# A change to a kernel

A Trainium2 kernel in raw Bass. Each change is traced through the code before it is run; then its result is given, and at the end why.

## The inputs

From the reference program:

~~~python
kernel_name = 'mk_lm_tower_d1_tok_ids4096_r4_5703ee'
_drawn_inputs = setup_inputs
def setup_inputs(seed: int=0):
    np.random.seed(seed)
    _w = jnp.asarray
    def _rec_inputs():
        import jax
        import jax.numpy as jnp
        _rk = jax.random.key(seed)
        x = jax.random.randint(jax.random.fold_in(_rk, 1), (4, 512), 0, 50399, jnp.int32)
        return x
    x = _rec_inputs()
    def _L0_tok_setup():
        import jax, jax.numpy as jnp
        import numpy as np
        SHARDS = 8
        VOCAB = 12600
        VS = VOCAB // SHARDS
        D = 1024
        SEQ = 512
        B = 4
        key = jax.random.key(seed)
        k1, k2, k3 = jax.random.split(key, 3)
        x = jax.random.randint(k1, (B, SEQ), 0, VOCAB, dtype=jnp.int32)
        kernel = jax.random.normal(k2, (SHARDS, VS, D), jnp.float32) * (1.0 / np.sqrt(VOCAB))
        bias = jnp.zeros((D,), jnp.float32)
        pos_emb = jax.random.normal(k3, (SEQ, D), jnp.float32) * 0.02
        return {'x': x, 'kernel': kernel, 'bias': bias, 'pos_emb': pos_emb}
    _L0_tok_all = _L0_tok_setup()
    _L0_tok_in = {k: v for k, v in _L0_tok_all.items() if k in ('kernel', 'bias', 'pos_emb')}
    del _L0_tok_all
    def _L0_attn_setup():
        import jax, jax.numpy as jnp
        import numpy as np
        B, S, EMB = (2, 512, 1024)
        NHEADS, KVHEADS, HEAD_D = (32, 8, 128)
        SPLITS = (NHEADS * HEAD_D, KVHEADS * HEAD_D, KVHEADS * HEAD_D)
        key = jax.random.key(seed)
        k1, k2, k3 = jax.random.split(key, 3)
        q = jax.random.normal(k1, (B, S, EMB), dtype=jnp.float32)
        w_qkv = jax.random.normal(k2, (sum(SPLITS), EMB), dtype=jnp.float32) * 0.02
        w_dense = jax.random.normal(k3, (EMB, NHEADS * HEAD_D), dtype=jnp.float32) * 0.02
        return {'q': q, 'w_qkv': w_qkv, 'w_dense': w_dense}
    _L0_attn_all = _L0_attn_setup()
    _L0_attn_in = {k: v for k, v in _L0_attn_all.items() if k in ('w_qkv', 'w_dense')}
    del _L0_attn_all
    def _L0_ffn_setup():
        import jax, jax.numpy as jnp
        import numpy as np
        B, L, H, Dh, M = (4, 512, 16, 64, 256)
        D = H * Dh
        key = jax.random.key(seed)
        kx, ku, kd, kp = jax.random.split(key, 4)
        x = jax.random.normal(kx, (B, L, D), dtype=jnp.float32)
        up = jax.random.normal(ku, (H, Dh, M), dtype=jnp.float32)
        down = jax.random.normal(kd, (H, M, Dh), dtype=jnp.float32)
        perm = jax.random.permutation(kp, D)
        return {'x': x, 'up': up, 'down': down, 'perm': perm}
    _L0_ffn_all = _L0_ffn_setup()
    _L0_ffn_in = {k: v for k, v in _L0_ffn_all.items() if k in ('up', 'down', 'perm')}
    del _L0_ffn_all
    return {'x': x, 'L0_tok_kernel': _L0_tok_in['kernel'], 'L0_tok_bias': _L0_tok_in['bias'], 'L0_tok_pos_emb': _L0_tok_in['pos_emb'], 'L0_attn_w_qkv': _L0_attn_in['w_qkv'], 'L0_attn_w_dense': _L0_attn_in['w_dense'], 'L0_ffn_up': _L0_ffn_in['up'], 'L0_ffn_down': _L0_ffn_in['down'], 'L0_ffn_perm': _L0_ffn_in['perm']}
def setup_inputs(seed=0):
    import zlib
    import numpy as np
    out = dict(_drawn_inputs(seed))
    spreads = {'L0_tok_bias': (0.0, 0.1)}
    factors = {'L0_tok_pos_emb': 3.367}
    for name, (base, spread) in spreads.items():
        noise = np.random.default_rng([zlib.crc32(name.encode()), seed]).standard_normal(out[name].shape)
        drawn = base * np.exp(spread * noise) if base else spread * noise
        out[name] = jnp.asarray(drawn.astype(out[name].dtype))
    for name, factor in factors.items():
        out[name] = (out[name] * factor).astype(out[name].dtype)
    return out
~~~

## The kernel

This version passes the check below. Parts that the changes do not touch are left out, as marked.

~~~python
from collections import namedtuple
from contextlib import ExitStack
import concourse.bass as bass
from concourse import mybir
F32 = mybir.dt.float32
F32R = mybir.dt.float32r
BF16 = mybir.dt.bfloat16
I32 = mybir.dt.int32
U32 = mybir.dt.uint32
ALU = mybir.AluOpType
ACT = mybir.ActivationFunctionType
P = 128
B, S, E = 4, 512, 1024
G, HQ, D = 8, 4, 128
KT = E // P
TT = S // P
SHARDS, VS = 8, 1575
VOCAB = SHARDS * VS
HEADS, DH, MH = 16, 64, 256
PAIRS = HEADS // 2
EDGE = 2 * (SHARDS - 1) + 1
SCALE = float(D) ** -0.5
EPS = 1e-5
LOWEST = -3.0e38
RAW, RW = 4, 11
P_OFF = [0, 128, 384, 768]
P_LEN = 1280
SC_AT = [(0, 0), (0, 256), (1, 0), (2, 0)]
PT_OFF = [0, 512, 896]
PT_LEN = 1152
Step = namedtuple("Step", "kind b g i")
FIRST = ("S0 N0 Q2 H0 H1 Ta0 H2 Tb0 S1 Q3 H3 N1 H4 H5 Ta1 H6 Tb1 S2 H7 Q0 N2 PV0 Ta2 Tb2 S3 PV1 K N3 Q1 Ta3 "
         "PV2 Tb3 V PV3 VT")
MID = ("S0 N0 Q2 D0 Ta0 D1 Tb0 S1 N1 Q3 D2 Ta1 D3 Tb1 S2 D4 D5 N2 D6 D7 PV0 Ta2 Q0 Tb2 S3 PV1 K N3 Q1 Ta3 "
       "PV2 Tb3 V PV3 VT")
STATS = ("S0 N0 Q2 D0 Ta0 D1 Tb0 S1 N1 Q3 D2 Ta1 D3 Tb1 S2 D4 D5 N2 D6 D7 Z0 PV0 Z1 Ta2 Z2 Q0 Z3 Tb2 S3 Z4 PV1 K "
# ... lines 37 to 39 left out
MLP = ("S0 N0 Q2 q D0 Ta0 f D1 Tb0 S1 N1 Q3 D2 Ta1 D3 Tb1 S2 p F D4 D5 N2 D6 r D7 u0 PV0 u1 "
       "Ta2 u2 Q0 u3 Tb2 S3 P PV1 o N3 K R Ta3 U0 PV2 U1 Tb3 U2 Q1 U3 V PV3 VT")
GATHER = ("S0 N0 Q2 q A D0 Ta0 D1 Tb0 S1 N1 Q3 G0 D2 Ta1 D3 Tb1 S2 G1 D4 D5 N2 D6 G2 D7 PV0 Ta2 Q0 Tb2 S3 PV1 G3 K N3 Q1 "
          "Ta3 PV2 Tb3 V PV3 VT")
EMBED = ("S0 N0 Q2 D0 B0 Ta0 D1 B1 Tb0 S1 N1 Q3 D2 B2 Ta1 D3 B3 Tb1 S2 D4 D5 N2 D6 D7 B4 PV0 B5 Ta2 Q0 B6 Tb2 S3 B7 "
         "PV1 K N3 Q1 Ta3 PV2 Tb3 V PV3 VT")
TURN = ("S0 N0 Q2 D0 Ta0 La D1 Tb0 S1 N1 Lb Q3 X0 Ta1 D2 X1 Tb1 S2 D3 D4 N2 X2 D5 X3 D6 X4 D7 X5 PV0 X6 Ta2 X7 Tb2 S3 "
        "PV1 Q0 N3 K Q1 Ta3 PV2 Tb3 V PV3 VT")
LAST = ("S0 N0 Q2 D0 Ta0 D1 Tb0 S1 N1 Q3 W D2 D3 Ta1 D4 Tb1 S2 D5 D6 N2 D7 PV0 Ta2 Tb2 S3 PV1 PV2 N3 Ta3 Tb3 PV3")
START = "A G0 G1 G2 G3 B0 B1 B2 B3 B4 B5 B6 B7 La Lb X0 X1 X2 X3 X4 X5 X6 X7 Q0 K Q1 V VT"
REST = "D0 D1 D2 D3 D4 Z0 Z1 D5 Z2 Z3 D6 D7 Z4 Z5 Z6 Z7 Y0 Y1"
def unit(order, b, g):
    n = 8 * b + g
    out = []
    for t in order.split():
        kind = t.rstrip("0123456789")
        i = int(t[len(kind):] or 0)
        pair = 2 * (g - 1)
        if kind in ("S", "N", "Ta", "Tb", "PV") or t in ("Q2", "Q3"):
            out.append(Step(kind, b, g, i))
        elif kind in ("Q", "K", "V", "VT"):
            out.append(Step(kind, (n + 1) // 8, (n + 1) % 8, i))
        elif kind == "D":
            out.append(Step(kind, (n - 1) // 8, (n - 1) % 8, i))
        elif kind == "H":
            out.append(Step(kind, b, 0, i))
        elif kind in ("A", "G", "B", "La", "Lb", "X"):
            out.append(Step(kind, b + 1, 0, i))
        elif kind in ("Z", "Y"):
            out.append(Step(kind, b - 1, 0, i))
        elif kind == "W":
            out.append(Step(kind, b, 0, 0))
        elif kind in ("f", "p", "r", "o"):
            out.append(Step(kind.upper(), b - 1, 0, pair))
        elif kind in ("F", "P", "R"):
            out.append(Step(kind, b - 1, 0, pair + 1))
        elif kind == "q":
            if pair > 0 and b > 0:
                out.append(Step("O", b - 1, 0, pair - 1))
        elif kind == "u":
            out.append(Step("U", b - 1, 0, 4 * pair + i))
        elif kind == "U":
            out.append(Step("U", b - 1, 0, 4 * (pair + 1) + i))
    return out
# ... lines 84 to 103 left out
STEPS = schedule()
JOBS = ("Q", "K", "V", "D", "H", "Z", "Y", "B", "X", "U", "O", "end U", "end O")
class Tally:
    def __init__(self):
        jobs = [s for s in STEPS if s.kind in JOBS]
        self.at = {s: n for n, s in enumerate(STEPS)}
        self.job = {s: n for n, s in enumerate(jobs)}
        self.qk = {s: n for n, s in enumerate(s for s in jobs if s.kind in ("Q", "K"))}
        self.tiles, self.tile, user = [], {}, []
# ... lines 113 to 130 left out
            self.tiles += own
            user += [s] * len(own)
        self.user, self.splits, place = user, {s: [] for s in STEPS}, 0
        for m in range(RW, len(self.tiles)):
            place = max(place, self.at[user[m - RW]])
            self.splits[STEPS[place]].append(m)
def tower_kernel(nc, x_cols, x_row, table, bias, pos, edge_cols, w_qkv, w_dense, w_up, w_down, perm_cols, out):
    scratch = nc.dram_tensor("h1_rows", [E, S], F32).ap()
    weights = {"qkv": w_qkv, "dense": w_dense, "up": w_up, "down": w_down}
    tally = Tally()
    job, splits, tiles = tally.job, tally.splits, tally.tiles
    NT = len(tiles)
    def bank(s):
        return job[s] % 2
    def full(s):
        return job[s] + 1
    def before(s):
        return job[s] // 2
    def head(s):
        return 4 * (8 * s.b + s.g) + s.i
    def turn_a(s):
        return 9 * (8 * s.b + s.g) + {"VT": 0, "Ta": 1 + 2 * s.i, "Tb": 2 + 2 * s.i}[s.kind]
    def turn_b(s):
        return 5 * (8 * s.b + s.g) + {"VT": 0, "Ta": 1 + s.i}[s.kind]
    ctx = ExitStack()
    with ctx:
        def sb(name, shape, dt, at=ctx):
            return at.enter_context(nc.sbuf_tensor(name, shape, dt))
        def ps(name, shape, dt=F32):
            return ctx.enter_context(nc.psum_tensor(name, shape, dt))
        def sem(name):
            return ctx.enter_context(nc.semaphore(name))
# ... lines 163 to 167 left out
        hacc = sb("hacc", [P, KT, S], F32)
# ... lines 169 to 186 left out
        prob = sb("prob", [P, P_LEN], F32)
# ... lines 188 to 196 left out
        ones = sb("ones", [P, P], F32)
        edges = sb("edges", [96, E], BF16)
        coef = sb("coef", [96, B * S], BF16)
        edge_consts = sb("edge_consts", [96, 3], F32)
        xi = sb("xi", [P, B * TT], I32)
        rows = sb("rows", [P, B * TT], I32)
        perm = sb("perm", [P, KT], I32)
        perm_out = sb("perm_out", [P, B, KT], I32)
        stats = sb("stats", [P, TT, 2, 6], F32)
        moments = sb("moments", [P, TT, 2], F32)
        var_eps = sb("var_eps", [P, TT], F32)
        inv_var = sb("inv_var", [P, TT], F32)
        rstd = sb("rstd", [P, TT], F32)
        shift = sb("shift", [P, TT], F32)
# ... lines 211 to 220 left out
            h_tok = sb("h_tok", [P, TT, E], F32, own)
            row_buf = sb("row_buf", [P, E], F32, own)
# ... lines 223 to 229 left out
        pv = ps("pv", [P, S])
        fb = ps("fb", [P, 2, S])
        const_in = sem("const_in")
        edge_in = sem("edge_in")
        edge_step = sem("edge_step")
        rows_ready = sem("rows_ready")
        zeroed = sem("zeroed")
        selected = sem("selected")
        pos_in = sem("pos_in")
        gathered = sem("gathered")
        h_step = sem("h_step")
        rstd_done = sem("rstd_done")
        row_ready = sem("row_ready")
        job_full = sem("job_full")
# ... lines 244 to 247 left out
        w_ready = sem("w_ready")
# ... lines 249 to 278 left out
        apart = sem("apart")
        end_weights = sem("end_weights")
        end_turned = [sem(f"end_turned{p}") for p in range(PAIRS)]
        end_centred = sem("end_centred")
        end_scaled = sem("end_scaled")
        def free(s):
            return bank_free[bank(s)], job[s] // 2 + 1
        block = ctx.enter_context(nc.Block())
        @block.sync
        def _(sp):
            def load(m):
                name, index = tiles[m]
                sp.dma_start(w_raw[:, m % RAW, :], weights[name][index]).then_inc(w_in[m % RAW], 16)
            sp.dma_start(xi[:, :], x_cols).then_inc(const_in, 16)
            sp.dma_start(perm[:, :], perm_cols).then_inc(const_in, 16)
            for part in range(3):
                at = slice(32 * part, 32 * part + 32)
                sp.dma_start(edge_consts[at, :], edge_cols).then_inc(const_in, 16)
                sp.dma_start(hacc[at, 0:4, :].rearrange("p a n -> p (a n)").bitcast(I32),
                             x_row.partition_broadcast(32)).then_inc(const_in, 16)
            for c in range(TT):
                sp.dma_start(h_tok[:, c, :], pos[c * P:(c + 1) * P, :]).then_inc(pos_in, 16)
            sp.wait_ge(zeroed, 1)
            shards = table.rearrange("(s v) e -> s v e", v=VS)
            n = SHARDS - 1
            for part in range(3):
                at = 32 * part
                sp.dma_start(row_buf[at:at + n, :], shards[0:n, VS - 1, :]).then_inc(edge_in, 16)
                sp.dma_start(row_buf[at + n:at + 2 * n, :], shards[1:SHARDS, 0, :]).then_inc(edge_in, 16)
                sp.dma_start(row_buf[at + 2 * n:at + EDGE, :], bias).then_inc(edge_in, 16)
            for m in range(RAW):
                load(m)
            for m in range(RW):
                sp.wait_ge(w_ready, m + 1)
                load(m + RAW)
            for s in STEPS:
                if s.kind == "A" and s.b > 0:
                    sp.wait_ge(job_full, full(Step("O", s.b - 2, 0, PAIRS - 1) if s.b > 1 else Step("H", 0, 0, 7)))
                    for c in range(TT):
                        sp.dma_start(h_tok[:, c, :], pos[c * P:(c + 1) * P, :]).then_inc(pos_in, 16)
                if s.kind == "D" and s.g == G - 1:
                    if s.i == 0 and s.b > 0:
                        sp.wait_ge(turned[0], 64 * s.b)
                        sp.wait_ge(turned[1], 64 * s.b)
                    sp.wait_ge(*free(s))
                    sp.dma_start(scratch[s.i * P:(s.i + 1) * P, :], hacc[:, s.i, :]).then_inc(stored, 16)
                if s.kind == "W":
                    sp.wait_ge(job_full, full(Step("Q", s.b, G - 1, HQ - 1)))
                    for p in range(PAIRS):
                        sp.dma_start(end_up[:, p, :], w_up[p]).then_inc(end_weights, 16)
                        sp.dma_start(end_down[:, p, :], w_down[p]).then_inc(end_weights, 16)
                for m in splits[s]:
                    if m + RAW < NT:
                        sp.wait_ge(w_ready, m + 1)
                        load(m + RAW)
        @block.tensor
        def _(pe):
            def product(dst, a_hi, a_lo, b_hi, b_lo, first, last):
                pe.matmul(dst, a_hi, b_hi, start=first, stop=False)
                pe.matmul(dst, a_hi, b_lo, start=False, stop=False)
                return pe.matmul(dst, a_lo, b_hi, start=False, stop=last)
# ... lines 340 to 353 left out
            def turn(at, c, t, j):
                return pe.transpose(tp[:, at, c:c + P], prob[:, P_OFF[t] + j * P:P_OFF[t] + (j + 1) * P], ident[:, :])
# ... lines 356 to 369 left out
            def start_job(s):
                if before(s) > 0:
                    pe.wait_ge(bank_free[bank(s)], before(s))
                return fb[:, bank(s), :]
            def four(dst, blocks):
                for j in range(4):
                    mm = pe.transpose(dst[:, j * P:(j + 1) * P], blocks(j), ident[:, :])
                mm.then_inc(job_full, 1)
            pe.wait_ge(zeroed, 4)
            pe.wait_ge(selected, 2)
            for s in STEPS:
# ... lines 381 to 437 left out
                elif s.kind == "Z":
                    half, c = s.i // 4, s.i % 4
                    if c == 0:
                        pe.wait_ge(*free(Step("D", s.b, G - 1, 4 * half + 3)))
                    four(start_job(s), lambda j: hacc[:, 4 * half + j, c * P:(c + 1) * P])
                elif s.kind == "Y":
                    pe.wait_ge(root_diag if s.i else mean_diag, s.b + 1)
                    dst = start_job(s)
                    pe.matmul(dst, ones[:, :], hp[:, 0, :] if s.i else y_raw[:, :], start=True, stop=True)\
                        .then_inc(job_full, 1)
                elif s.kind == "B":
                    c, half = s.i // 2, s.i % 2
                    if s.i == 0:
                        pe.wait_ge(edge_step, 9)
                    dst = start_job(s)
                    pe.matmul(dst, coef[:, s.b * S + c * P:s.b * S + (c + 1) * P], edges[:, half * S:(half + 1) * S],
                              start=True, stop=True).then_inc(job_full, 1)
                elif s.kind == "X":
                    c, half = s.i // 2, s.i % 2
                    if half == 0:
                        pe.wait_ge(row_ready, 4 * s.b + (c + 1))
                    four(start_job(s), lambda j: row_buf[:, (4 * half + j) * P:(4 * half + j + 1) * P])
                elif s.kind == "U":
                    p, w = s.i // 4, s.i % 4
                    m = tally.tile[s]
                    if w == 0:
                        pe.wait_ge(y_ready, PAIRS * s.b + p + 1)
                        pe.wait_ge(w_ready, m + 1)
                    dst = start_job(s)
                    cols = slice(w * P, (w + 1) * P)
                    product(dst, w_hi[:, m % RW, cols], w_lo[:, m % RW, cols], y_hi[:, :], y_lo[:, :], True, True)\
                        .then_inc(job_full, 1)
                elif s.kind == "end U":
                    p, w = s.i // 4, s.i % 4
# ... lines 472 to 484 left out
                elif s.kind == "O":
# ... lines 486 to 488 left out
                    for w in range(4):
# ... lines 490 to 492 left out
                        mm = product(dst, w_hi[:, m % RW, cols], w_lo[:, m % RW, cols], g_hi[:, w, :], g_lo[:, w, :],
                                     w == 0, w == 3)
                    mm.then_inc(job_full, 1)
        @block.scalar
        def _(act):
            copy = ACT.Copy
            def split(m):
                act.wait_ge(w_in[m % RAW], 16 * (m // RAW + 1))
                act.activation(w_hi[:, m % RW, :], w_raw[:, m % RAW, :], copy).then_inc(w_rounded, 1)
            def normalise_tokens(b, c):
                if c > 0:
                    act.wait_ge(job_full, full(Step("X", b, 0, 2 * c - 1)))
                act.activation(row_buf[:, :], h_tok[:, c, :], ACT.Identity,
                               scale=rstd[:, c:c + 1], bias=shift[:, c:c + 1]).then_inc(row_ready, 1)
            for m in range(RW):
                split(m)
            for s in STEPS:
                if s.kind == "S":
                    act.wait_ge(max_ready, head(s) + 1)
# ... lines 512 to 552 left out
                elif s.kind == "Y":
                    act.wait_ge(job_full, full(s))
                    act.activation((rstd2 if s.i else mean2)[:, :], fb[:, bank(s), :], copy)\
                       .then_inc(bank_free[bank(s)], 1)
                elif s.kind == "Z" and s.i == 7:
                    act.wait_ge(stat_step, 6 * s.b + 6)
                    act.activation(root2[:, :], inv_var2[:, :], ACT.Sqrt).then_inc(root_done, 1)
                elif s.kind == "La":
                    act.wait_ge(h_step, 15 * s.b + 14)
                    act.activation(rstd[:, :], inv_var[:, :], ACT.Sqrt).then_inc(rstd_done, 1)
                elif s.kind == "Lb":
                    act.wait_ge(h_step, 15 * s.b + 15)
                    normalise_tokens(s.b, 0)
                elif s.kind == "X":
                    c, half = s.i // 2, s.i % 2
                    act.wait_ge(job_full, full(s))
                    act.activation(xn_hi[:, 4 * half:4 * half + 4, c * P:(c + 1) * P],
                                   fb[:, bank(s), :].rearrange("p (j t) -> p j t", j=4), copy).then_inc(x_hi, 1)
                    if half == 1 and c + 1 < TT:
                        normalise_tokens(s.b, c + 1)
                elif s.kind == "P":
                    n = PAIRS * s.b + s.i
                    act.wait_ge(scaled, n + 1)
                    if n > 0:
                        act.wait_ge(job_full, full(Step("U", (n - 1) // PAIRS, 0, 4 * ((n - 1) % PAIRS) + 3)))
                    act.activation(y_hi[:, :], y_raw[:, :], copy).then_inc(y_rounded, 1)
                elif s.kind == "U":
                    p, w = s.i // 4, s.i % 4
                    n = 2 * (PAIRS * s.b + p)
                    act.wait_ge(job_full, full(s))
                    if n > 0 or w > 1:
                        act.wait_ge(g_low_dve if w % 2 else g_low_pool, n + w // 2)
# ... lines 585 to 589 left out
                elif s.kind == "end U":
                    p, w = s.i // 4, s.i % 4
                    if p > 1 and w == 0:
                        act.wait_ge(job_full, full(Step("end O", s.b, 0, p - 2)))
                    act.wait_ge(job_full, full(s))
                    act.activation(end_g[:, s.i % PAIRS, :], fb[:, bank(s), :], ACT.Gelu)\
                       .then_inc(bank_free[bank(s)], 1)
                for m in splits[s]:
                    act.wait_ge(job_full, full(tally.user[m - RW]))
                    split(m)
        @block.vector
        def _(dve):
            dve.memset(row_buf[:, :], 0.0).then_inc(zeroed, 1)
            for t, value in ((mask[:, :], 0.0), (ident[:, :], 0.0), (ones[:, :], 1.0)):
                dve.memset(t, value).then_inc(zeroed, 1)
            dve.memset(pt3_hi[:, :, :].bitcast(F32), 0.0).then_inc(zeroed, 1)
            dve.memset(pt3_lo[:, :, :].bitcast(F32), 0.0).then_inc(pv_free, 1)
            dve.wait_ge(const_in, 128)
            dve.tensor_scalar(rows[:, :], xi[:, :], 0, VOCAB - 1, ALU.max, ALU.min).then_inc(rows_ready, 1)
            steps = [0]
            def step(ins):
                ins.then_inc(edge_step, 1)
                steps[0] += 1
                dve.wait_ge(edge_step, steps[0])
            dve.wait_ge(edge_in, 144)
            edge_rows = row_buf[0:96, :]
            step(dve.tensor_scalar(edge_rows, edge_rows, edge_consts[:, 2:3], None, ALU.mult))
            step(dve.tensor_copy(edges[:, :], edge_rows))
            step(dve.tensor_tensor(edge_rows, edge_rows, edges[:, :], ALU.subtract))
            step(dve.tensor_copy(edges[32:64, :], row_buf[32:64, :]))
            step(dve.tensor_copy(edges[64:96, :], row_buf[64:96, :]))
            step(dve.tensor_tensor(row_buf[64:96, :], row_buf[64:96, :], edges[64:96, :], ALU.subtract))
            step(dve.tensor_copy(edges[64:96, :], row_buf[64:96, :]))
            step(dve.tensor_scalar(coef[:, :], hacc[0:96, 0:4, :].rearrange("p a n -> p (a n)").bitcast(I32),
                                   edge_consts[:, 0:1], edge_consts[:, 1:2], ALU.mult, ALU.is_ge))
            for b in range(B):
                ins = dve.tensor_scalar(perm_out[:, b, :], perm[:, :], b * E, None, ALU.add)
            step(ins)
            dve.wait_ge(selected, 2)
            for s in STEPS:
                if s.kind == "S":
# ... lines 631 to 659 left out
                elif s.kind == "Tb":
                    r = s.i % 2
                    dve.wait_ge(tpa_hi, turn_a(s) + 1)
                    dve.tensor_tensor(pt_lo[:, r, 896:PT_LEN], tp[:, 0, 0:256], pt_hi[:, r, 896:PT_LEN],
                                      ALU.subtract).then_inc(tpa_free, 1)
                elif s.kind == "PV":
                    dve.wait_ge(at_rounded, head(s) + 1)
                    dve.tensor_tensor(at_lo[:, s.i, :], pv[:, :], at_hi[:, s.i, :], ALU.subtract).then_inc(pv_free, 1)
                elif s.kind in ("Q", "K"):
                    hi, lo = (k_hi[:, :], k_lo[:, :]) if s.kind == "K" else (q_hi[:, s.i % 2, :], q_lo[:, s.i % 2, :])
                    dve.wait_ge(split_hi, tally.qk[s] + 1)
                    dve.tensor_tensor(lo, fb[:, bank(s), :], hi, ALU.subtract).then_inc(bank_free[bank(s)], 1)
                elif s.kind == "VT":
                    dve.wait_ge(tpa_hi, turn_a(s) + 1)
                    dve.tensor_tensor(v_lo[:, 0:2, :], tp[:, 0, 0:256].rearrange("p (j d) -> p j d", j=2),
                                      v_hi[:, 0:2, :], ALU.subtract).then_inc(tpa_free, 1)
                    dve.wait_ge(tpb_hi, turn_b(s) + 1)
                    dve.tensor_tensor(v_lo[:, 2:4, :], tp[:, 1, 0:256].rearrange("p (j d) -> p j d", j=2),
                                      v_hi[:, 2:4, :], ALU.subtract).then_inc(tpb_free, 1)
                elif s.kind == "D":
                    if s.g == 0 and s.i % 4 == 0:
                        dve.wait_ge(*free(Step("H", s.b, 0, s.i + 3)))
                    dve.wait_ge(job_full, full(s))
                    dve.tensor_tensor(hacc[:, s.i, :], hacc[:, s.i, :], fb[:, bank(s), :], ALU.add)\
                       .then_inc(bank_free[bank(s)], 1)
                elif s.kind == "Z":
# ... lines 686 to 688 left out
                    if s.i == 7:
# ... lines 690 to 704 left out
                        for n in range(TT):
                            ins = dve.tensor_scalar(hp[:, 0, n * P:(n + 1) * P], ident[:, :], root2[:, n:n + 1], None,
                                                    ALU.mult)
                        ins.then_inc(root_diag, 1)
                elif s.kind == "B":
                    c, half = s.i // 2, s.i % 2
                    at = h_tok[:, c, half * S:(half + 1) * S]
                    if s.i == 0:
                        dve.wait_ge(gathered, 64 * s.b + 64)
                    dve.wait_ge(job_full, full(s))
                    dve.tensor_tensor(at, at, fb[:, bank(s), :], ALU.add).then_inc(bank_free[bank(s)], 1)
                    dve.wait_ge(*free(s))
                    dve.bn_stats(stats[:, c, half, :], at).then_inc(h_step, 1)
                    if half == 1:
                        dve.wait_ge(h_step, 15 * s.b + (3 * c + 2))
                        dve.sem_inc(apart, 1)
                        dve.bn_aggr(moments[:, c, :], stats[:, c, :, :]).then_inc(h_step, 1)
                elif s.kind == "La":
                    dve.wait_ge(h_step, 15 * s.b + 12)
                    dve.tensor_scalar(var_eps[:, :], moments[:, :, 1], EPS, None, ALU.add).then_inc(h_step, 1)
                    dve.wait_ge(h_step, 15 * s.b + 13)
                    dve.reciprocal(inv_var[:, :], var_eps[:, :]).then_inc(h_step, 1)
                elif s.kind == "Lb":
                    dve.wait_ge(rstd_done, s.b + 1)
                    dve.scalar_tensor_tensor(out=shift[:, :], in0=moments[:, :, 0], scalar=-1.0, in1=rstd[:, :],
                                             op0=ALU.mult, op1=ALU.mult).then_inc(h_step, 1)
                elif s.kind == "X":
                    c, half = s.i // 2, s.i % 2
                    at = (slice(None), slice(4 * half, 4 * half + 4), slice(c * P, (c + 1) * P))
                    dve.wait_ge(x_hi, 8 * s.b + (s.i + 1))
                    dve.tensor_tensor(xn_lo[at], fb[:, bank(s), :].rearrange("p (j t) -> p j t", j=4),
                                      xn_hi[at], ALU.subtract).then_inc(bank_free[bank(s)], 1)
                elif s.kind == "P":
                    n = PAIRS * s.b + s.i
# ... lines 739 to 770 left out
        def _(pool):
# ... lines 772 to 774 left out
            pool.affine_select(out=ident[:, :], in_=ident[:, :], compare_op=ALU.not_equal, fill=1.0,
                               base=0, pattern=[[-1, P]], channel_multiplier=1).then_inc(selected, 1)
            def low(m):
                pool.wait_ge(w_rounded, m + 1)
                pool.tensor_tensor(w_lo[:, m % RW, :], w_raw[:, m % RAW, :], w_hi[:, m % RW, :], ALU.subtract)\
                    .then_inc(w_ready, 1)
            for s in STEPS:
                if s.kind == "G":
                    pool.wait_ge(rows_ready, 1)
                    pool.wait_ge(pos_in, 64 * s.b + 64)
                    pool.indirect_dma_start(
                        out=h_tok[:, s.i, :], out_offset=None, in_=table,
                        in_offset=bass.IndirectOffsetOnAxis(
                            ap=rows[:, TT * s.b + s.i:TT * s.b + s.i + 1].bitcast(U32), axis=0),
                        compute_op=ALU.add).then_inc(gathered, 16)
                    if s.b == 0 and s.i == TT - 1:
                        for m in range(RW):
                            low(m)
                elif s.kind == "end F":
                    if s.i == 0:
                        pool.wait_ge(stored, 128 * B)
                    pool.indirect_dma_start(
                        out=end_rows[:, s.i, :], out_offset=None, in_=scratch,
                        in_offset=bass.IndirectOffsetOnAxis(ap=perm[:, s.i:s.i + 1].bitcast(U32), axis=0))\
                        .then_inc(end_turned[s.i], 16)
                elif s.kind == "end O":
                    pool.wait_ge(*free(s))
                    pool.indirect_dma_start(
                        out=out, out_offset=bass.IndirectOffsetOnAxis(ap=perm_out[:, s.b, s.i:s.i + 1].bitcast(U32),
# ... lines 804 to 816 left out
                elif s.kind == "U" and s.i % 2 == 0:
                    w = s.i % 4
                    pool.wait_ge(g_rounded, 32 * s.b + s.i + 1)
                    pool.tensor_tensor(g_lo[:, w, :], g_raw[:, 0, :], g_hi[:, w, :], ALU.subtract)\
                        .then_inc(g_low_pool, 1)
                elif s.kind == "O":
                    n = PAIRS * s.b + s.i
                    pool.wait_ge(*free(s))
                    pool.wait_ge(edge_step, 9)
                    pool.indirect_dma_start(
                        out=out, out_offset=bass.IndirectOffsetOnAxis(ap=perm_out[:, s.b, s.i:s.i + 1].bitcast(U32),
                                                                      axis=0),
                        in_=hp[:, n % 2, :], in_offset=None).then_inc(scattered[n % 2], 16)
                for m in splits[s]:
                    low(m)
            pool.wait_ge(scattered[0], 16 * B * PAIRS // 2)
            pool.wait_ge(scattered[1], 16 * B * PAIRS // 2)
def kernel(x, L0_tok_kernel, L0_tok_bias, L0_tok_pos_emb, L0_attn_w_qkv, L0_attn_w_dense,
           L0_ffn_up, L0_ffn_down, L0_ffn_perm):
# ... lines 836 to 839 left out
    x_cols = x.reshape(B * TT, P).T
    x_row = x.reshape(1, B * S)
    table = np.asarray(L0_tok_kernel).reshape(VOCAB, E)
    edge_cols = np.zeros((32, 3), np.float32)
    edge_cols[:, 1], edge_cols[:, 2] = 1, 1
    n = SHARDS - 1
    for s in range(n):
        edge_cols[s, 0:2] = 1, (s + 1) * VS
        edge_cols[n + s, 0:2] = -1, 1 - (s + 1) * VS
    edge_cols[2 * n] = 0, 0, SHARDS
    w = np.asarray(L0_attn_w_qkv).reshape(G * (HQ + 2), D, KT, P).transpose(0, 2, 3, 1)
    order = []
    for g in range(G):
# ... lines 853 to 864 left out
    perm_cols = np.asarray(L0_ffn_perm).reshape(KT, P).T
# ... lines 866 to 873 left out
    args = [nc.dram_tensor(f"in_{name}", a.shape, mybir.dt.from_np(a.dtype), kind="ExternalInput").ap()
            for name, a in arrays.items()]
    out = nc.dram_tensor("out_rows", [B * E, S], F32, kind="ExternalOutput").ap()
# ... lines 877 to 881 left out
~~~

## The check

Each version is built for the chip and then run in the instruction-level simulator with its race detector on. The run must end, and the outputs must be finite and agree with the reference within bounds. A version can fail by a data race, a semaphore race, a deadlock, NaN or inf, wrong values, a read of memory that it has not written, or a refusal by the build. The simulator fills memory that was never written with NaN and refuses most reads of bytes that still belong to an earlier tile.

## Change 1, to the kernel above

~~~diff
--- before.py
+++ after.py
@@ -18,7 +18,7 @@
 VOCAB = SHARDS * VS
 HEADS, DH, MH = 16, 64, 256
 PAIRS = HEADS // 2
-EDGE = 2 * (SHARDS - 1) + 1
+EDGE = 2 * (SHARDS - 1) + SHARDS
 SCALE = float(D) ** -0.5
 EPS = 1e-5
 LOWEST = -3.0e38
@@ -43,10 +43,11 @@
           "Ta3 PV2 Tb3 V PV3 VT")
 EMBED = ("S0 N0 Q2 D0 B0 Ta0 D1 B1 Tb0 S1 N1 Q3 D2 B2 Ta1 D3 B3 Tb1 S2 D4 D5 N2 D6 D7 B4 PV0 B5 Ta2 Q0 B6 Tb2 S3 B7 "
          "PV1 K N3 Q1 Ta3 PV2 Tb3 V PV3 VT")
-TURN = ("S0 N0 Q2 D0 Ta0 La D1 Tb0 S1 N1 Lb Q3 X0 Ta1 D2 X1 Tb1 S2 D3 D4 N2 X2 D5 X3 D6 X4 D7 X5 PV0 X6 Ta2 X7 Tb2 S3 "
+TURN = ("S0 N0 Q2 D0 Ta0 La4 D1 Tb0 S1 N1 Lb4 Q3 X0 Ta1 D2 X1 Tb1 S2 D3 D4 N2 X2 D5 X3 D6 X4 D7 X5 PV0 X6 Ta2 X7 Tb2 S3 "
         "PV1 Q0 N3 K Q1 Ta3 PV2 Tb3 V PV3 VT")
 LAST = ("S0 N0 Q2 D0 Ta0 D1 Tb0 S1 N1 Q3 W D2 D3 Ta1 D4 Tb1 S2 D5 D6 N2 D7 PV0 Ta2 Tb2 S3 PV1 PV2 N3 Ta3 Tb3 PV3")
-START = "A G0 G1 G2 G3 B0 B1 B2 B3 B4 B5 B6 B7 La Lb X0 X1 X2 X3 X4 X5 X6 X7 Q0 K Q1 V VT"
+START = ("A G0 G1 G2 G3 B0 B1 La0 B2 Lb0 B3 La1 X0 X1 Lb1 B4 B5 La2 X2 X3 Lb2 B6 B7 La3 X4 X5 Lb3 X6 X7 Q0 K Q1 "
+         "V VT")
 REST = "D0 D1 D2 D3 D4 Z0 Z1 D5 Z2 Z3 D6 D7 Z4 Z5 Z6 Z7 Y0 Y1"
 def unit(order, b, g):
     n = 8 * b + g
@@ -131,9 +132,13 @@
             self.tiles += own
             user += [s] * len(own)
         self.user, self.splits, place = user, {s: [] for s in STEPS}, 0
+        for m in range(RW):
+            first = Step("X", 0, 0, min(m // 2 * 2 + 1, 7)) if m < 8 else Step("Q", 0, 0, 0)
+            self.splits[first].append(m)
         for m in range(RW, len(self.tiles)):
             place = max(place, self.at[user[m - RW]])
             self.splits[STEPS[place]].append(m)
+        self.la = {s: n for n, s in enumerate(s for s in STEPS if s.kind == "La")}
 def tower_kernel(nc, x_cols, x_row, table, bias, pos, edge_cols, w_qkv, w_dense, w_up, w_down, perm_cols, out):
     scratch = nc.dram_tensor("h1_rows", [E, S], F32).ap()
     weights = {"qkv": w_qkv, "dense": w_dense, "up": w_up, "down": w_down}
@@ -197,7 +202,7 @@
         ones = sb("ones", [P, P], F32)
         edges = sb("edges", [96, E], BF16)
         coef = sb("coef", [96, B * S], BF16)
-        edge_consts = sb("edge_consts", [96, 3], F32)
+        edge_consts = sb("edge_consts", [96, 2], F32)
         xi = sb("xi", [P, B * TT], I32)
         rows = sb("rows", [P, B * TT], I32)
         perm = sb("perm", [P, KT], I32)
@@ -230,14 +235,21 @@
         pv = ps("pv", [P, S])
         fb = ps("fb", [P, 2, S])
         const_in = sem("const_in")
+        xi_in = sem("xi_in")
+        x_row_in = sem("x_row_in")
         edge_in = sem("edge_in")
         edge_step = sem("edge_step")
         rows_ready = sem("rows_ready")
         zeroed = sem("zeroed")
         selected = sem("selected")
-        pos_in = sem("pos_in")
-        gathered = sem("gathered")
-        h_step = sem("h_step")
+        coef_rest = sem("coef_rest")
+        pos_in = [sem(f"pos_in{c}") for c in range(TT)]
+        gathered = [sem(f"gathered{c}") for c in range(TT)]
+        h_added = sem("h_added")
+        h_stats = sem("h_stats")
+        h_moments = sem("h_moments")
+        var_step = sem("var_step")
+        shift_done = sem("shift_done")
         rstd_done = sem("rstd_done")
         row_ready = sem("row_ready")
         job_full = sem("job_full")
@@ -281,6 +293,8 @@
         end_turned = [sem(f"end_turned{p}") for p in range(PAIRS)]
         end_centred = sem("end_centred")
         end_scaled = sem("end_scaled")
+        def normal(b, c):
+            return prob[:, 0:E] if b == 0 and c % 2 else row_buf[:, :]
         def free(s):
             return bank_free[bank(s)], job[s] // 2 + 1
         block = ctx.enter_context(nc.Block())
@@ -289,15 +303,17 @@
             def load(m):
                 name, index = tiles[m]
                 sp.dma_start(w_raw[:, m % RAW, :], weights[name][index]).then_inc(w_in[m % RAW], 16)
-            sp.dma_start(xi[:, :], x_cols).then_inc(const_in, 16)
-            sp.dma_start(perm[:, :], perm_cols).then_inc(const_in, 16)
+            def positions():
+                for c in range(TT):
+                    sp.dma_start(h_tok[:, c, :], pos[c * P:(c + 1) * P, :]).then_inc(pos_in[c], 16)
+            def token_row(at, t0, t1, done):
+                sp.dma_start(hacc[at, 0:4, :].rearrange("p a n -> p (a n)")[:, t0:t1].bitcast(I32),
+                             x_row[:, t0:t1].partition_broadcast(32)).then_inc(done, 16)
+            sp.dma_start(xi[:, :], x_cols).then_inc(xi_in, 16)
             for part in range(3):
                 at = slice(32 * part, 32 * part + 32)
                 sp.dma_start(edge_consts[at, :], edge_cols).then_inc(const_in, 16)
-                sp.dma_start(hacc[at, 0:4, :].rearrange("p a n -> p (a n)").bitcast(I32),
-                             x_row.partition_broadcast(32)).then_inc(const_in, 16)
-            for c in range(TT):
-                sp.dma_start(h_tok[:, c, :], pos[c * P:(c + 1) * P, :]).then_inc(pos_in, 16)
+                token_row(at, 0, S, const_in)
             sp.wait_ge(zeroed, 1)
             shards = table.rearrange("(s v) e -> s v e", v=VS)
             n = SHARDS - 1
@@ -305,17 +321,17 @@
                 at = 32 * part
                 sp.dma_start(row_buf[at:at + n, :], shards[0:n, VS - 1, :]).then_inc(edge_in, 16)
                 sp.dma_start(row_buf[at + n:at + 2 * n, :], shards[1:SHARDS, 0, :]).then_inc(edge_in, 16)
-                sp.dma_start(row_buf[at + 2 * n:at + EDGE, :], bias).then_inc(edge_in, 16)
+                sp.dma_start(row_buf[at + 2 * n:at + EDGE, :], bias.partition_broadcast(SHARDS)).then_inc(edge_in, 16)
+            positions()
             for m in range(RAW):
                 load(m)
-            for m in range(RW):
-                sp.wait_ge(w_ready, m + 1)
-                load(m + RAW)
+            sp.dma_start(perm[:, :], perm_cols).then_inc(x_row_in, 16)
+            for part in range(3):
+                token_row(slice(32 * part, 32 * part + 32), S, B * S, x_row_in)
             for s in STEPS:
                 if s.kind == "A" and s.b > 0:
                     sp.wait_ge(job_full, full(Step("O", s.b - 2, 0, PAIRS - 1) if s.b > 1 else Step("H", 0, 0, 7)))
-                    for c in range(TT):
-                        sp.dma_start(h_tok[:, c, :], pos[c * P:(c + 1) * P, :]).then_inc(pos_in, 16)
+                    positions()
                 if s.kind == "D" and s.g == G - 1:
                     if s.i == 0 and s.b > 0:
                         sp.wait_ge(turned[0], 64 * s.b)
@@ -447,8 +463,10 @@
                         .then_inc(job_full, 1)
                 elif s.kind == "B":
                     c, half = s.i // 2, s.i % 2
-                    if s.i == 0:
-                        pe.wait_ge(edge_step, 9)
+                    if s.b == 0 and s.i == 0:
+                        pe.wait_ge(edge_step, 7)
+                    if s.b == 1 and s.i == 0:
+                        pe.wait_ge(coef_rest, 1)
                     dst = start_job(s)
                     pe.matmul(dst, coef[:, s.b * S + c * P:s.b * S + (c + 1) * P], edges[:, half * S:(half + 1) * S],
                               start=True, stop=True).then_inc(job_full, 1)
@@ -456,7 +474,7 @@
                     c, half = s.i // 2, s.i % 2
                     if half == 0:
                         pe.wait_ge(row_ready, 4 * s.b + (c + 1))
-                    four(start_job(s), lambda j: row_buf[:, (4 * half + j) * P:(4 * half + j + 1) * P])
+                    four(start_job(s), lambda j: normal(s.b, c)[:, (4 * half + j) * P:(4 * half + j + 1) * P])
                 elif s.kind == "U":
                     p, w = s.i // 4, s.i % 4
                     m = tally.tile[s]
@@ -500,12 +518,12 @@
                 act.wait_ge(w_in[m % RAW], 16 * (m // RAW + 1))
                 act.activation(w_hi[:, m % RW, :], w_raw[:, m % RAW, :], copy).then_inc(w_rounded, 1)
             def normalise_tokens(b, c):
-                if c > 0:
+                if b > 0 and c > 0:
                     act.wait_ge(job_full, full(Step("X", b, 0, 2 * c - 1)))
-                act.activation(row_buf[:, :], h_tok[:, c, :], ACT.Identity,
+                elif c > 1:
+                    act.wait_ge(job_full, full(Step("X", b, 0, 2 * c - 3)))
+                act.activation(normal(b, c), h_tok[:, c, :], ACT.Identity,
                                scale=rstd[:, c:c + 1], bias=shift[:, c:c + 1]).then_inc(row_ready, 1)
-            for m in range(RW):
-                split(m)
             for s in STEPS:
                 if s.kind == "S":
                     act.wait_ge(max_ready, head(s) + 1)
@@ -558,17 +576,18 @@
                     act.wait_ge(stat_step, 6 * s.b + 6)
                     act.activation(root2[:, :], inv_var2[:, :], ACT.Sqrt).then_inc(root_done, 1)
                 elif s.kind == "La":
-                    act.wait_ge(h_step, 15 * s.b + 14)
-                    act.activation(rstd[:, :], inv_var[:, :], ACT.Sqrt).then_inc(rstd_done, 1)
+                    cs = slice(s.i, s.i + 1) if s.i < TT else slice(0, TT)
+                    act.wait_ge(var_step, 2 * tally.la[s] + 2)
+                    act.activation(rstd[:, cs], inv_var[:, cs], ACT.Sqrt).then_inc(rstd_done, 1)
                 elif s.kind == "Lb":
-                    act.wait_ge(h_step, 15 * s.b + 15)
-                    normalise_tokens(s.b, 0)
+                    act.wait_ge(shift_done, tally.la[Step("La", *s[1:])] + 1)
+                    normalise_tokens(s.b, s.i % TT)
                 elif s.kind == "X":
                     c, half = s.i // 2, s.i % 2
                     act.wait_ge(job_full, full(s))
                     act.activation(xn_hi[:, 4 * half:4 * half + 4, c * P:(c + 1) * P],
                                    fb[:, bank(s), :].rearrange("p (j t) -> p j t", j=4), copy).then_inc(x_hi, 1)
-                    if half == 1 and c + 1 < TT:
+                    if s.b > 0 and half == 1 and c + 1 < TT:
                         normalise_tokens(s.b, c + 1)
                 elif s.kind == "P":
                     n = PAIRS * s.b + s.i
@@ -595,7 +614,8 @@
                     act.activation(end_g[:, s.i % PAIRS, :], fb[:, bank(s), :], ACT.Gelu)\
                        .then_inc(bank_free[bank(s)], 1)
                 for m in splits[s]:
-                    act.wait_ge(job_full, full(tally.user[m - RW]))
+                    if m >= RW:
+                        act.wait_ge(job_full, full(tally.user[m - RW]))
                     split(m)
         @block.vector
         def _(dve):
@@ -604,27 +624,26 @@
                 dve.memset(t, value).then_inc(zeroed, 1)
             dve.memset(pt3_hi[:, :, :].bitcast(F32), 0.0).then_inc(zeroed, 1)
             dve.memset(pt3_lo[:, :, :].bitcast(F32), 0.0).then_inc(pv_free, 1)
-            dve.wait_ge(const_in, 128)
+            dve.wait_ge(xi_in, 16)
             dve.tensor_scalar(rows[:, :], xi[:, :], 0, VOCAB - 1, ALU.max, ALU.min).then_inc(rows_ready, 1)
+            def coefficients(t0, t1):
+                return dve.tensor_scalar(coef[:, t0:t1],
+                                         hacc[0:96, 0:4, :].rearrange("p a n -> p (a n)")[:, t0:t1].bitcast(I32),
+                                         edge_consts[:, 0:1], edge_consts[:, 1:2], ALU.mult, ALU.is_ge)
             steps = [0]
             def step(ins):
                 ins.then_inc(edge_step, 1)
                 steps[0] += 1
                 dve.wait_ge(edge_step, steps[0])
+            dve.wait_ge(const_in, 96)
+            step(coefficients(0, S))
             dve.wait_ge(edge_in, 144)
-            edge_rows = row_buf[0:96, :]
-            step(dve.tensor_scalar(edge_rows, edge_rows, edge_consts[:, 2:3], None, ALU.mult))
-            step(dve.tensor_copy(edges[:, :], edge_rows))
-            step(dve.tensor_tensor(edge_rows, edge_rows, edges[:, :], ALU.subtract))
+            step(dve.tensor_copy(edges[:, :], row_buf[0:96, :]))
+            step(dve.tensor_tensor(row_buf[0:96, :], row_buf[0:96, :], edges[:, :], ALU.subtract))
             step(dve.tensor_copy(edges[32:64, :], row_buf[32:64, :]))
             step(dve.tensor_copy(edges[64:96, :], row_buf[64:96, :]))
             step(dve.tensor_tensor(row_buf[64:96, :], row_buf[64:96, :], edges[64:96, :], ALU.subtract))
             step(dve.tensor_copy(edges[64:96, :], row_buf[64:96, :]))
-            step(dve.tensor_scalar(coef[:, :], hacc[0:96, 0:4, :].rearrange("p a n -> p (a n)").bitcast(I32),
-                                   edge_consts[:, 0:1], edge_consts[:, 1:2], ALU.mult, ALU.is_ge))
-            for b in range(B):
-                ins = dve.tensor_scalar(perm_out[:, b, :], perm[:, :], b * E, None, ALU.add)
-            step(ins)
             dve.wait_ge(selected, 2)
             for s in STEPS:
                 if s.kind == "S":
@@ -669,6 +688,12 @@
                     hi, lo = (k_hi[:, :], k_lo[:, :]) if s.kind == "K" else (q_hi[:, s.i % 2, :], q_lo[:, s.i % 2, :])
                     dve.wait_ge(split_hi, tally.qk[s] + 1)
                     dve.tensor_tensor(lo, fb[:, bank(s), :], hi, ALU.subtract).then_inc(bank_free[bank(s)], 1)
+                    if s == Step("K", 0, 0, 0):
+                        dve.wait_ge(x_row_in, 64)
+                        coefficients(S, B * S).then_inc(coef_rest, 1)
+                        for b in range(B):
+                            ins = dve.tensor_scalar(perm_out[:, b, :], perm[:, :], b * E, None, ALU.add)
+                        ins.then_inc(coef_rest, 1)
                 elif s.kind == "VT":
                     dve.wait_ge(tpa_hi, turn_a(s) + 1)
                     dve.tensor_tensor(v_lo[:, 0:2, :], tp[:, 0, 0:256].rearrange("p (j d) -> p j d", j=2),
@@ -709,25 +734,27 @@
                 elif s.kind == "B":
                     c, half = s.i // 2, s.i % 2
                     at = h_tok[:, c, half * S:(half + 1) * S]
-                    if s.i == 0:
-                        dve.wait_ge(gathered, 64 * s.b + 64)
+                    if half == 0:
+                        dve.wait_ge(gathered[c], 16 * s.b + 16)
                     dve.wait_ge(job_full, full(s))
                     dve.tensor_tensor(at, at, fb[:, bank(s), :], ALU.add).then_inc(bank_free[bank(s)], 1)
                     dve.wait_ge(*free(s))
-                    dve.bn_stats(stats[:, c, half, :], at).then_inc(h_step, 1)
+                    dve.bn_stats(stats[:, c, half, :], at).then_inc(h_stats, 1)
                     if half == 1:
-                        dve.wait_ge(h_step, 15 * s.b + (3 * c + 2))
-                        dve.sem_inc(apart, 1)
-                        dve.bn_aggr(moments[:, c, :], stats[:, c, :, :]).then_inc(h_step, 1)
+                        dve.wait_ge(h_stats, 8 * s.b + s.i + 1)
+                        dve.bn_aggr(moments[:, c, :], stats[:, c, :, :]).then_inc(h_moments, 1)
                 elif s.kind == "La":
-                    dve.wait_ge(h_step, 15 * s.b + 12)
-                    dve.tensor_scalar(var_eps[:, :], moments[:, :, 1], EPS, None, ALU.add).then_inc(h_step, 1)
-                    dve.wait_ge(h_step, 15 * s.b + 13)
-                    dve.reciprocal(inv_var[:, :], var_eps[:, :]).then_inc(h_step, 1)
+                    cs = slice(s.i, s.i + 1) if s.i < TT else slice(0, TT)
+                    n = 2 * tally.la[s]
+                    dve.wait_ge(h_moments, TT * s.b + min(s.i + 1, TT))
+                    dve.tensor_scalar(var_eps[:, cs], moments[:, cs, 1], EPS, None, ALU.add).then_inc(var_step, 1)
+                    dve.wait_ge(var_step, n + 1)
+                    dve.reciprocal(inv_var[:, cs], var_eps[:, cs]).then_inc(var_step, 1)
                 elif s.kind == "Lb":
-                    dve.wait_ge(rstd_done, s.b + 1)
-                    dve.scalar_tensor_tensor(out=shift[:, :], in0=moments[:, :, 0], scalar=-1.0, in1=rstd[:, :],
-                                             op0=ALU.mult, op1=ALU.mult).then_inc(h_step, 1)
+                    cs = slice(s.i, s.i + 1) if s.i < TT else slice(0, TT)
+                    dve.wait_ge(rstd_done, tally.la[Step("La", *s[1:])] + 1)
+                    dve.scalar_tensor_tensor(out=shift[:, cs], in0=moments[:, cs, 0], scalar=-1.0, in1=rstd[:, cs],
+                                             op0=ALU.mult, op1=ALU.mult).then_inc(shift_done, 1)
                 elif s.kind == "X":
                     c, half = s.i // 2, s.i % 2
                     at = (slice(None), slice(4 * half, 4 * half + 4), slice(c * P, (c + 1) * P))
@@ -781,15 +808,12 @@
             for s in STEPS:
                 if s.kind == "G":
                     pool.wait_ge(rows_ready, 1)
-                    pool.wait_ge(pos_in, 64 * s.b + 64)
+                    pool.wait_ge(pos_in[s.i], 16 * s.b + 16)
                     pool.indirect_dma_start(
                         out=h_tok[:, s.i, :], out_offset=None, in_=table,
                         in_offset=bass.IndirectOffsetOnAxis(
                             ap=rows[:, TT * s.b + s.i:TT * s.b + s.i + 1].bitcast(U32), axis=0),
-                        compute_op=ALU.add).then_inc(gathered, 16)
-                    if s.b == 0 and s.i == TT - 1:
-                        for m in range(RW):
-                            low(m)
+                        compute_op=ALU.add).then_inc(gathered[s.i], 16)
                 elif s.kind == "end F":
                     if s.i == 0:
                         pool.wait_ge(stored, 128 * B)
@@ -822,7 +846,7 @@
                 elif s.kind == "O":
                     n = PAIRS * s.b + s.i
                     pool.wait_ge(*free(s))
-                    pool.wait_ge(edge_step, 9)
+                    pool.wait_ge(coef_rest, 2)
                     pool.indirect_dma_start(
                         out=out, out_offset=bass.IndirectOffsetOnAxis(ap=perm_out[:, s.b, s.i:s.i + 1].bitcast(U32),
                                                                       axis=0),
@@ -840,13 +864,13 @@
     x_cols = x.reshape(B * TT, P).T
     x_row = x.reshape(1, B * S)
     table = np.asarray(L0_tok_kernel).reshape(VOCAB, E)
-    edge_cols = np.zeros((32, 3), np.float32)
-    edge_cols[:, 1], edge_cols[:, 2] = 1, 1
+    edge_cols = np.zeros((32, 2), np.float32)
+    edge_cols[:, 1] = 1
     n = SHARDS - 1
     for s in range(n):
-        edge_cols[s, 0:2] = 1, (s + 1) * VS
-        edge_cols[n + s, 0:2] = -1, 1 - (s + 1) * VS
-    edge_cols[2 * n] = 0, 0, SHARDS
+        edge_cols[s] = 1, (s + 1) * VS
+        edge_cols[n + s] = -1, 1 - (s + 1) * VS
+    edge_cols[2 * n:2 * n + SHARDS] = 0, 0
     w = np.asarray(L0_attn_w_qkv).reshape(G * (HQ + 2), D, KT, P).transpose(0, 2, 3, 1)
     order = []
     for g in range(G):
~~~

### Trace

1. The hunks in diff order.
 - `EDGE` goes from 15 to 22.
 - `TURN` uses La4 and Lb4. `START` interleaves B, La, Lb and X per token block.
 - The Tally places weight tiles 0..10 and adds the index `la`.
 - `edge_consts` has two columns.
 - Semaphores: `xi_in`, `x_row_in`, `coef_rest`, arrays `pos_in`/`gathered`, and `h_step` split into `h_added`, `h_stats`, `h_moments`, `var_step`, `shift_done`.
 - `normal` picks `prob` or `row_buf`.
 - SP: DMAs split and reordered, bias on eight rows, preload loop gone.
 - PE: B waits and X source.
 - ACT: first splits moved, La/Lb by column.
 - DVE: coefficients in two parts, scaling removed, B/La/Lb counters, `apart` increment gone.
 - Pool: per-block waits, early `low` loop gone, `coef_rest`.
 - Host: `edge_cols`.

2. Edge arithmetic. Row blocks start at 0, 32 and 64. With n=7, rows 0..6 and 7..13 hold shard edges, and rows 14..21 hold bias, within 32. Rows 22..31 keep the memset zero. Bias rows have constants 0,0, so `x*0 >= 0` gives 1: eight ones times bias replaces one row scaled by 8. Unused rows have 0,1, so 0>=1 gives 0. The other rows were multiplied by 1 before. The three-way bf16 split is unchanged, so the values agree.

3. The bias operand: `bias.partition_broadcast(SHARDS)` into `[8, E]`. `x_row`, of one row, is broadcast the same way to 32 partitions. The declaration of the bias array is left out; its earlier destination was one row. Nothing printed contradicts it.

4. Counts before B. `const_in` gets 3 x 2 x 16 = 96, and DVE waits 96. `xi_in` gets 16. `edge_in` gets 9 x 16 = 144. Steps are coefficients 1, copy 2, subtract 3, copies 4 and 5, subtract 6, copy 7. PE waits 7 for batch 0. It reads coef columns 0..511, written by step 1. The edge DMAs still follow `zeroed` 1, after the `row_buf` memset.

5. Is the remaining coef written before use, and is `hacc` intact? SP issues perm and three rows into `hacc` columns 512..2047, giving `x_row_in` 64 with no wait on any step. DVE waits 64 after K(0,0) and reads `[:, 512:2048]`, then increments `coef_rest` to 1, and perm_out brings 2. PE waits 1 at B of batch 1, and pool waits 2 at O. Could an H result overwrite `hacc` earlier? The writer of H is left out. Jobs 0..15 are B and X, then Q0=16, K=17, Q1=18, V=19, Q2=20, H0=21. Q2 on bank 0 needs `bank_free[0]` 10, which includes Q1 freed by DVE, later than the coefficient instruction in DVE's strict FIFO. PE issues H0 after Q2, so any write fed by H0 comes after the read. `end F` reads perm only after `stored`, itself behind DVE's D work.

6. Gather chain. SP fills block c and raises `pos_in[c]` to 16. Pool waits 16b+16 on its own block, then gathers with add, then `gathered[c]`. DVE waits 16b+16 when half is 0; half 1 follows. For batch 3 both are 64. Each semaphore has one DMA in flight; batch 1's positions follow H7's `job_full`, after all batch 0 blocks were gathered.

7. Statistics. In batch 0, i=1, `h_stats` is 2 and the wait is 2; in batch 3, i=7, it is 32. `h_moments` is 1 at La0, 4 at La3; La4 of batch 1 waits 4+4=8. `la` runs 0..3 in START, then 4, 5, 6. La0: `var_step` 1 then 2, ACT waits 2. La4 of batch 1: DVE waits 9, ACT waits 10. `rstd_done` and `shift_done` wait 5. `Step("La", *s[1:])` keeps b, g, i, so Lb4 finds La4. Does dropping `dve.sem_inc(apart, 1)` lose an order? The wait on `h_stats` still stands between `bn_stats` and `bn_aggr`, as the Trainium skill's VectorE page requires for a same-engine read after write. Other users of `apart` are in lines left out.
   Column reuse: batch 1's reciprocal follows DVE's `rstd_done` waits of batch 0, and batch 1's shift follows ACT's La, later than its old reads.

8. The deadlock question in START. DVE: B0 B1 La0 B2 Lb0 B3 La1 X0 X1 Lb1 B4. ACT: La0 Lb0 La1 X0 X1 Lb1. PE: B0..B3 X0 X1 B4 B5 X2. X0 is job 4 and needs two frees of bank 0, B0 and B2. Its `row_ready` 1 comes from Lb0. ACT's La1 needs DVE's La1, which precedes DVE's wait for `x_hi` 1. X2 needs `row_ready` 2 from ACT's Lb1, after DVE's Lb1, after `x_hi` 2, after PE's X1. No edge points backward. The last trip, X6, needs `row_ready` 4 from Lb3 by the same pattern.

9. `normal` buffers. c=0 writes `row_buf`, after the edge steps through `shift_done`. c=1 writes `prob[:, 0:1024]`, inside 1280 columns and fp32 like `row_buf`. c=2 waits for X1, the last read of c=0; c=3 waits for X3, the last read of c=1. Batch 1 c=0 reuses `row_buf` after ACT itself waited for X5. Who next writes `prob`? ACT's V does, through `v_feat`, which is `prob[:, 0:S]`, after waiting for V's `job_full`; the softmax lines are partly left out, but ACT's S waits `max_ready`, and both need results computed by PE after X7; the skill says matmuls complete in program order. So the transposes of block 3 have finished.

10. Weight tiles. m=0,1 go to X1, 2,3 to X3, 4,5 to X5, 6,7 to X7, 8..10 to Q(0,0,0). SP loads 0..3 up front; at X1 it waits `w_ready` 1 and loads 4, then 2 and loads 5. ACT at X1 has passed X1's `job_full`, rounds tile 0, and pool's `low(0)` follows. At X5, tile 4 was loaded at X1. Could Q0 need a tile rounded after it? A job's 8 x 128 columns span 1024, and a tile has at least the 512 columns U reads, so Q0 uses at most two tiles, both ready by X1; V uses up to tile 7, ready by X7. Tiles 11 and 12 append after 8..10 at Q0, keeping order, and need Q0 finished. Raw slot reuse waits for `w_ready`, which covers both readers.

11. Operand legality: one-column slices `[P,1]` for ACT and DVE are ordinary. The two inputs of each tensor operation start on the same partition. `edge_consts` pointers are both fp32. Memory shrinks slightly.

12. Weighing: no printed line gives an unordered access, wrong count or cycle. The riskiest new access is ACT writing block tokens into `prob`, closed by the X wait and by V's `job_full` and `max_ready` behind PE's order. Next is the late `hacc` read, closed by Q2's `bank_free` wait. Remaining doubt sits in the hidden schedule and bias shape. The forecast is a pass.

Verdict before the run: it passes the check (chance of passing: 84 in 100).

### Result

The version passed the check. It also gave the right result on a Trainium2 chip.

## Why change 1 passed

A near version failed with a data race:

~~~text
RaceCondition: Single-core race (core 0)
READ(edges) without proper synchronization with prior op WRITE(edges) which is DVE instruction #15, but this READ is only synchronized with DVE instructions through #14.
Prior Instruction I-22917 : DVE TensorCopy wait:S[edge_step]>=7 out=[dt.bfloat16@edges_set+65536:[[1024, 32], [1, 1024]]] in=[dt.float32@row_buf_set+65536:[[1024, 32], [1, 1024]]]  update:S[edge_step]++1
[cut]
~~~

From that version to this one:

~~~diff
--- before.py
+++ after.py
@@ -640,11 +640,9 @@
             dve.wait_ge(edge_in, 144)
             step(dve.tensor_copy(edges[:, :], row_buf[0:96, :]))
-            for part in (1, 2):
-                for again in range(part):
-                    at = slice(32 * part, 32 * part + 32)
-                    if again > 0:
-                        step(dve.tensor_copy(edges[at, :], row_buf[at, :]))
-                    step(dve.tensor_tensor(row_buf[at, :], row_buf[at, :], edges[at, :], ALU.subtract))
-                step(dve.tensor_copy(edges[at, :], row_buf[at, :]))
+            step(dve.tensor_tensor(row_buf[0:96, :], row_buf[0:96, :], edges[:, :], ALU.subtract))
+            step(dve.tensor_copy(edges[32:64, :], row_buf[32:64, :]))
+            step(dve.tensor_copy(edges[64:96, :], row_buf[64:96, :]))
+            step(dve.tensor_tensor(row_buf[64:96, :], row_buf[64:96, :], edges[64:96, :], ALU.subtract))
+            step(dve.tensor_copy(edges[64:96, :], row_buf[64:96, :]))
             dve.wait_ge(selected, 2)
             for s in STEPS:
~~~

The change makes PE start on batch 0 with `pe.wait_ge(edge_step, 7)`. That constant must equal the number of `step(...)` calls on DVE, since every B matmul reads all 96 partitions of `edges`, over half of its columns. Here the calls are: coefficients 1, full copy 2, 96-row subtract 3, copy of rows 32..63 4, copy of rows 64..95 5, subtract 6, last copy 7. The seventh increment belongs to the last write of `edges`.

The near version kept subtracts per part: coefficients 1, copy 2, then part 1 gives subtract 3 and copy 4, and part 2 gives subtract 5, copy 6, subtract 7, copy 8. The message shows exactly that eighth instruction: a DVE TensorCopy on 32 partitions of `edges`, itself waiting `edge_step` >= 7, while the READ is ordered only through DVE #14. Counting six memsets, the `rows` clamp and eight steps puts that copy at #15. The reader is likely the B matmul, which the message does not name.

Merging the two first subtracts removes one step; rows 0..31 are subtracted too, harmlessly, because their part of `edges` is already written. The rule, from code and message: a count wait covers only the increments it counts.

The trace in hindsight. The forecast was right. Step 4 decided it: it counted seven steps, the last a copy into `edges`, and matched PE's 7. Step 10's tile widths rest on a guess from U, as the tile list and Q lines are left out; step 5 rests on a job order from the partly hidden schedule; step 3 on an undeclared bias shape; step 9 on hidden softmax lines. The pass in the simulator settles the bias shape, and the right result on the chip agrees with it. The final weighing named `prob` and `hacc` as the riskiest places but not the `edge_step` count, where the near version broke.

To carry over. When a setup chain with one increment per step is shortened and its consumer waits on a literal, count the calls, loops unrolled, and check that the last write of the shared buffer carries no increment beyond that literal.
